# Wider catch-up products for late slots, and a rearranged output tail: row scaling split between two engines, verdict flag, output waits

A Trainium2 kernel in raw Bass, reviewed for correctness before it was run.

## The reference

~~~python
import numpy as np
import jax
import jax.numpy as jnp
def _softmax(x, axis=-1):
    return jax.nn.softmax(x, axis=axis)
def _gelu(x):
    return jax.nn.gelu(x, approximate=True)
def _silu(x):
    return jax.nn.silu(x)
def _sigmoid(x):
    return jax.nn.sigmoid(x)
def _layernorm(x, axis=-1, eps=1e-05):
    m = jnp.mean(x, axis=axis, keepdims=True)
    v = jnp.var(x, axis=axis, keepdims=True)
    return (x - m) / jnp.sqrt(v + eps)
def _scatter_add(tgt, idx, src, axis=0):
    return tgt.at[idx].add(src)
def _segment_sum(src, seg, n):
    return jax.ops.segment_sum(src, seg, n)
kernel_name = 'mk_adj_resnorm_d2_adj_r2_a623fd'
def setup_inputs(seed: int=0):
    np.random.seed(seed)
    _w = jnp.asarray
    def _rec_inputs():
        import jax
        import jax.numpy as jnp
        _gk = jax.random.key(seed)
        x = -0.000929 + 1 * jax.random.normal(jax.random.fold_in(_gk, 1), (8192, 64), jnp.float32)
        _a = jax.random.bernoulli(jax.random.fold_in(_gk, 2), 0.000488281, (8192, 8192))
        _a = jnp.logical_or(_a, jnp.swapaxes(_a, -1, -2))
        _a = jnp.logical_or(_a, jnp.eye(8192, dtype=bool))
        _af = _a.astype(jnp.float32)
        adj = _af
        return (x, adj)
    x, adj = _rec_inputs()
    def _L0_gnn_setup():
        import jax, jax.numpy as jnp
        import numpy as np
        N, D_IN, D_OUT = (8192, 64, 64)
        AVG_DEG = 32.0
        L2_EPS = 1e-12
        key = jax.random.key(seed)
        kx, ka, kw, kb = jax.random.split(key, 4)
        X = jax.random.normal(kx, (N, D_IN), dtype=jnp.float32)
        adj = (jax.random.uniform(ka, (N, N)) < AVG_DEG / N).astype(jnp.float32)
        bound = 1.0 / np.sqrt(2 * D_IN)
        W = jax.random.uniform(kw, (2 * D_IN, D_OUT), dtype=jnp.float32, minval=-bound, maxval=bound)
        b = jax.random.uniform(kb, (D_OUT,), dtype=jnp.float32, minval=-bound, maxval=bound)
        return {'X': X, 'adj': adj, 'W': W, 'b': b}
    _L0_gnn_all = _L0_gnn_setup()
    _L0_gnn_in = {k: v for k, v in _L0_gnn_all.items() if k in ('W', 'b')}
    del _L0_gnn_all
    def _L1_gnn_setup():
        import jax, jax.numpy as jnp
        import numpy as np
        N = 8192
        F = 64
        O = 64
        key = jax.random.key(seed)
        k1, k2, k3 = jax.random.split(key, 3)
        features = jax.random.normal(k1, (N, F), dtype=jnp.float32)
        adj = jax.random.uniform(k2, (N, N), dtype=jnp.float32)
        W = jax.random.normal(k3, (O, 2 * F), dtype=jnp.float32)
        return {'features': features, 'adj': adj, 'W': W}
    _L1_gnn_all = _L1_gnn_setup()
    _L1_gnn_in = {k: v for k, v in _L1_gnn_all.items() if k in ('W',)}
    del _L1_gnn_all
    return {'x': x, 'adj': adj, 'L0_gnn_W': _L0_gnn_in['W'], 'L0_gnn_b': _L0_gnn_in['b'], 'L1_gnn_W': _L1_gnn_in['W']}
def reference(x, adj, L0_gnn_W, L0_gnn_b, L1_gnn_W):
    import jax
    import jax.numpy as jnp
    def _L0_gnn_ref(X, adj, W, b):
        import jax, jax.numpy as jnp
        import numpy as np
        N, D_IN, D_OUT = (8192, 64, 64)
        AVG_DEG = 32.0
        L2_EPS = 1e-12
        deg = jnp.clip(jnp.sum(adj, axis=1, keepdims=True) + 1.0, 1.0, None)
        h_neigh = (adj @ X + X) / deg
        concat = jnp.concatenate([X, h_neigh], axis=1)
        z = concat @ W + b
        out = jax.nn.relu(z)
        norm = jnp.linalg.norm(out, axis=1, keepdims=True)
        return out / jnp.maximum(norm, L2_EPS)
    def _L1_gnn_ref(features, adj, W):
        import jax, jax.numpy as jnp
        import numpy as np
        N = 8192
        F = 64
        O = 64
        deg = jnp.sum(adj, axis=1, keepdims=True)
        neigh = adj @ features / (deg + 1.0)
        data = jnp.concatenate([features, neigh], axis=-1)
        return data @ W.T
    x = _layernorm(x + _L0_gnn_ref(x, adj, L0_gnn_W, L0_gnn_b), axis=-1)
    x = _layernorm(x + _L1_gnn_ref(x, adj, L1_gnn_W), axis=-1)
    return x
_drawn_inputs = setup_inputs
def setup_inputs(seed=0):
    import zlib
    import numpy as np
    out = dict(_drawn_inputs(seed))
    spreads = {}
    factors = {'L0_gnn_b': 2.874}
    for name, (base, spread) in spreads.items():
        noise = np.random.default_rng([zlib.crc32(name.encode()), seed]).standard_normal(out[name].shape)
        drawn = base * np.exp(spread * noise) if base else spread * noise
        out[name] = jnp.asarray(drawn.astype(out[name].dtype))
    for name, factor in factors.items():
        out[name] = (out[name] * factor).astype(out[name].dtype)
    return out
~~~

## The kernel before

This version passed the check below.

Parts that the change does not touch are left out, as marked.

~~~python
from contextlib import ExitStack
import concourse.bass as bass
from concourse import mybir
F32 = mybir.dt.float32
F16 = mybir.dt.float16
BF16 = mybir.dt.bfloat16
FP8 = mybir.dt.float8e4
U8 = mybir.dt.uint8
U16 = mybir.dt.uint16
U32 = mybir.dt.uint32
I32 = mybir.dt.int32
ALU = mybir.AluOpType
ACT = mybir.ActivationFunctionType
AX_X = mybir.AxisListType.X
N = 8192
F = 64
P = 128
NB = N // P
CH = 2048
NC = N // CH
CB = CH // P
R = 6
BR = 4
NE = NB // BR
START = [0, 12, 20, 28, 36, 44, 52]
LAG = 4
NQ = len(START)
W = 8
HP = 2 * F
XW = HP + 1
GW = HP + XW
PK = P // 8
PKW = PK // 4
TG = 8
NA = 4
NV = NB // TG
VR = 6
BIT4 = 0x40404040
EPS = 1e-5
XS = 2.0 ** 11
GS = 2.0 ** 7
CS = 2 * XS
XSQ_MAX, XSQ_MIN = 1000.0, 2.0 ** -14
W_MAX = 7.9
ROUND = 8388608.0
def low(q):
    return max(0, START[q] - LAG)
def seg(slot):
    return max(q for q in range(NQ) if START[q] <= slot)
def row_seg(n):
    return seg(min(n + 1, NB - 1))
TAIL = low(NQ - 1)
WIDTH = [W] * (NQ - 1) + [NB - TAIL]
ROWS = [START[s + 1] - 1 for s in range(NQ - 1)] + [NB]
BASE = [sum(ROWS[t] * WIDTH[t] * PKW for t in range(s)) for s in range(NQ + 1)]
def piece(slot):
    q = seg(slot)
    end = START[q + 1] if q + 1 < NQ else NB
    j, steps = slot - START[q], end - START[q]
    return j * ROWS[q - 1] // steps, (j + 1) * ROWS[q - 1] // steps
PIECE = max(piece(n)[1] - piece(n)[0] for n in range(START[1], NB))
def turn(slot):
    return slot - START[1]
class Links:
    def __init__(self, eng, sem):
        self.eng, self.sem, self.n = eng, sem, 0
    def __call__(self, ins):
        self.n += 1
        ins.then_inc(self.sem, 1)
        self.eng.wait_ge(self.sem, self.n)
class LoopLinks:
    def __init__(self, eng, sem, settle, base):
        self.eng, self.sem, self.settle, self.base, self.n = eng, sem, settle, base, 0
    def __call__(self, ins):
        self.n += 1
        ins.then_inc(self.sem, 1)
        value = self.base + self.n
        if not isinstance(value, int):
# ... lines 79 to 83 left out
def gnn_kernel(nc, x, adj, w0, b0, w1, out):
    ctx = ExitStack()
    with ctx:
        def sb(name, shape, dt):
            return ctx.enter_context(nc.sbuf_tensor(name, shape, dt))
        def ps(name, shape, dt):
            return ctx.enter_context(nc.psum_tensor(name, shape, dt))
        def sem(name):
            return ctx.enter_context(nc.semaphore(name))
# ... lines 93 to 96 left out
        store = sb("store", [P, BASE[NQ]], U32)
        u_sb = sb("u_sb", [P, PIECE * W, P], FP8)
        xh = sb("xh", [P, NB, GW + 1], F16)
        xl = sb("xl", [P, NB, 2 * F], F32)
        agg = sb("agg", [P, 2, BR, GW], F32)
# ... lines 102 to 114 left out
        bad = sb("bad", [P, 4], F32)
        bad_i = sb("bad_i", [1, 1], I32)
        ident = sb("ident", [P, P], F32)
        id8 = sb("id8", [P, P], FP8)
# ... lines 119 to 171 left out
        s_ups = sem("s_ups")
        s_uadd = sem("s_uadd")
        s_mean = sem("s_mean")
        s_catps = sem("s_catps")
# ... lines 176 to 194 left out
        s_o_dve = sem("s_o_dve")
        s_out = [sem(f"s_out{i}") for i in range(4)]
        s_bad = sem("s_bad")
        s_badps = sem("s_badps")
        s_flag = sem("s_flag")
        s_dve = sem("s_dve")
        s_pool = sem("s_pool")
# ... lines 202 to 211 left out
        def lows(n):
            return low(row_seg(n))
        agg_flat = agg[:, :, :, :].rearrange("p a k f -> p (a k f)")
        hs_flat = half_sum[:, :, :].rearrange("p n c -> p (n c)")
# ... lines 216 to 223 left out
        GQ = NB // BR
# ... lines 225 to 246 left out
            eng.wait_ge(s_const, 1)
        def if_bad(eng, general):
            eng.wait_ge(s_flag, 1)
            verdict = eng.value_load(bad_i[0:1, 0:1], min_val=0, max_val=P)
            with eng.If(verdict != 0):
                for i in range(4):
                    eng.wait_ge(s_out[i], 16 * NV // 4)
                general()
        block = ctx.enter_context(nc.Block())
        @block.sync
        def _(sp):
            for n in range(NB):
                for c in range(NC):
                    t = n * NC + c
                    if t >= R:
                        sp.wait_ge(s_e, t - R + 1)
                        sp.wait_ge(s_half, t - R + 1)
                    sp.dma_start(a_in[:, t % R, :], adj_v[n, :, c * CH:(c + 1) * CH]).then_inc(s_in[t % R], 16)
            for g in range(NV):
                if g < NA:
                    sp.wait_ge(s_o, g + 1)
                else:
                    sp.wait_ge(s_o_dve, g - NA + 1)
                sp.dma_start(out_g[g, :, :, :], o_sb[:, g % 4, :, :]).then_inc(s_out[g % 4], 16)
            for i in range(4):
                sp.wait_ge(s_out[i], 16 * NV // 4)
            def general_sp():
                sp.sem_inc(g_out, 16)
                for q in range(NC):
                    sp.dma_start(g_feat[:, q * CB:(q + 1) * CB, 0:F], x_v[:, q * CB:(q + 1) * CB, :]).then_inc(g_x, 16)
                for layer in range(2):
                    with sp.Fori(0, NB) as n:
                        for c in range(NC):
                            sp.wait_ge(g_tps, n * GQ + (layer * NB * GQ + 1))
                            sp.dma_start(a_in[:, c, :], adj_v[bass.ds(n, 1), :, c * CH:(c + 1) * CH]
                                         .rearrange("a p c -> (a p) c")).then_inc(g_in[c], 16)
                with sp.Fori(0, NE) as e:
                    sp.wait_ge(g_o, e + 1)
                    sp.dma_start(out_v[bass.ds(e, 1), :, :, :].rearrange("a p k f -> (a p) k f"),
                                 o_sb[:, 0, 0:BR, :]).then_inc(g_out, 16)
                sp.wait_ge(g_out, 16 * NE + 16)
            if_bad(sp, general_sp)
        @block.tensor
        def _(pe):
            def pack_chunk(n, c):
                pe.wait_ge(s_e, n * NC + c + 1)
                if c % 2 == 0 and n:
                    pe.wait_ge(s_pk, (n - 1) * 2 + c // 2 + 1)
                for b in range(CB):
                    at = ((c % 2) * CB + b) * PK
                    last = nc.tensor.matmul(p_ps[:, c // 2, at:at + PK], e8[:, c, b * P:(b + 1) * P],
                                            pow_bf[:, :], start=True, stop=True)
                last.then_inc(s_pps, 1)
            def sum_quarter(n, i):
                if i % 2 == 0:
                    pe.wait_ge(s_t, n * 2 + i // 2 + 1)
                if i == 0 and n >= 2:
                    pe.wait_ge(s_agg, n - 1)
                if n == 0:
                    pe.wait_ge(s_xlo, i + 1)
                for b in range(i * CB, (i + 1) * CB):
                    at = 0 if b < lows(n) else HP
                    last = nc.tensor.matmul(s_ps[:, n % 2, at:GW], t_sb[:, b, :], xh[:, b, at:GW],
                                            start=(b == 0), stop=False)
                if i == 3:
                    last = nc.tensor.matmul(s_ps[:, n % 2, HP:GW], id8[:, :], xh[:, n, HP:GW],
                                            start=False, stop=True)
                if i % 2:
                    last.then_inc(s_sum, 1)
            def catch_up(n, half_of):
                q, (r0, r1) = seg(n), piece(n)
                if half_of == 0:
                    pe.wait_ge(s_u, turn(n) + 1)
                    if turn(n):
                        pe.wait_ge(s_uadd, turn(n))
                half = (r1 - r0 + 1) // 2
                for r in (range(half), range(half, r1 - r0))[half_of]:
                    for b in range(W):
                        for part in range(2):
                            last = nc.tensor.matmul(u_rows[:, r, 0:F], u_sb[:, r * W + b, :],
                                                    xh[:, low(q - 1) + b, part * F:(part + 1) * F],
                                                    start=(b + part == 0), stop=(b + part == W))
                    if r == r1 - r0 - 1:
                        last.then_inc(s_ups, 1)
            def transpose_cat(e):
                pe.wait_ge(s_mean, e + 1)
                if e:
                    pe.wait_ge(s_ht, e)
                for k in range(BR):
                    last = nc.tensor.transpose(c_ps[:, k, :], xl[:, e * BR + k, :], ident[:, :])
                last.then_inc(s_catps, 1)
            def dense_products(src, w, bias):
                for k in range(BR):
                    last = nc.tensor.matmul(z_flat[:, k * F:(k + 1) * F], src[:, k, :], w[:, :],
                                            start=True, stop=not bias)
                    if bias:
                        last = nc.tensor.matmul(z_flat[:, k * F:(k + 1) * F], ones_f[0:1, :], b0_sb[0:1, :],
                                                start=False, stop=True)
                return last
            def dense(e):
                pe.wait_ge(s_catt, e + 1)
                if e:
                    pe.wait_ge(s_acc, e)
                if e == 0:
                    pe.wait_ge(s_b0, 1)
                nc.tensor.matmul(z_flat[:, 0:BR * F], ones_bf[:, :], b0_rows[:, :, :].rearrange("p k f -> p (k f)"),
                                 start=True, stop=False)
                for k in range(BR):
                    last = nc.tensor.matmul(z_flat[:, k * F:(k + 1) * F], cat_t[:, k, :], w0_sb[:, :],
                                            start=False, stop=(k == BR - 1))
                last.then_inc(s_zps, 1)
            def transpose_h(e):
                pe.wait_ge(s_hn, e + 1)
                for k in range(BR):
                    last = nc.tensor.transpose(c_ps[0:F, k, :], h_sb[:, k, :], ident[:, :])
                last.then_inc(s_htps, 1)
            def dense_h(e):
# ... lines 364 to 366 left out
                for k in range(BR):
                    last = nc.tensor.matmul(z_ps[:, k, :], h_t[:, k, :], w2_sb[:, :], start=True, stop=True)
                last.then_inc(s_gps, 1)
            def tail_sums(j):
                pe.wait_ge(s_v, j + 1)
                if j >= 3:
                    pe.wait_ge(s_vadd, j - 2)
                at = TAIL + (j // NV) * W
                for r in range(TG):
                    for b in range(W):
                        if j < NV:
                            last = nc.tensor.matmul(v_ps[j % 3][:, r, :], v_sb[:, j % VR, r * W + b, :],
                                                    xh[:, at + b, 0:HP], start=(b == 0), stop=(b == W - 1))
                            continue
                        for part in range(2):
                            last = nc.tensor.matmul(v_ps[j % 3][:, r, 0:F], v_sb[:, j % VR, r * W + b, :],
                                                    xh[:, at + b, part * F:(part + 1) * F],
                                                    start=(b + part == 0), stop=(b + part == W))
                last.then_inc(s_vps, 1)
            def general_pe():
                for t in (g_tps, g_use, g_catps):
                    pe.sem_inc(t, 1)
                for layer in range(2):
                    w, bias = ((w0_sb, True), (w1_sb, False))[layer]
                    def transpose_group(n, g):
# ... lines 392 to 395 left out
                        for b in range(BR):
                            col = (g * BR + b) * P
                            last = nc.tensor.transpose(tf_ps[g % 2][:, b, :],
                                                       a_in[:, col // CH, col % CH:col % CH + P], ident[:, :])
                        last.then_inc(g_tps, 1)
                    pe.wait_ge(g_ready, layer * NE + 1)
                    with pe.Fori(0, NB) as n:
# ... lines 403 to 405 left out
                        for g in range(GQ):
# ... lines 407 to 409 left out
                            for b in range(BR):
                                last = nc.tensor.matmul(s_ps[:, 0, 0:F + 1], g_t[:, g % 2, b, :],
                                                        g_feat[:, g * BR + b, :],
                                                        start=(g == 0 and b == 0), stop=(g == GQ - 1 and b == BR - 1))
                            last.then_inc(g_use, 1)
                    with pe.Fori(0, NE) as e:
                        b = e + layer * NE
                        pe.wait_ge(g_cat, b + 1)
                        for k in range(BR):
                            last = nc.tensor.transpose(c_ps[:, k, :], cat[:, k, :], ident[:, :])
                        last.then_inc(g_catps, 1)
                        pe.wait_ge(g_catt, b + 1)
# ... lines 422 to 430 left out
            for n in range(NB):
# ... lines 432 to 434 left out
                for c in range(NC):
# ... lines 436 to 438 left out
                    if n == START[seg(n)] and n and c == 0:
                        pe.wait_ge(s_glo, low(seg(n)) // BR)
                    if n:
                        sum_quarter(n - 1, c)
# ... lines 443 to 451 left out
            pe.wait_ge(s_agg, NB)
            pe.wait_ge(s_uadd, NB - START[1])
            tail_sums(0)
            transpose_cat(e)
# ... lines 456 to 466 left out
            for j in range(NV, 2 * NV):
                tail_sums(j)
                if j == NV + 4:
                    pe.wait_ge(s_bad, 1)
                    nc.tensor.matmul(c_ps[0:1, 0, 0:1], bad[:, 0:1], ones_f[:, 0:1], start=True,
                                     stop=True).then_inc(s_badps, 1)
            if_bad(pe, general_pe)
        @block.scalar
        def _(act):
# ... lines 476 to 501 left out
            def take_cat(e):
# ... lines 503 to 505 left out
                nc.scalar.copy(cat_t[:, :, :].rearrange("p k i -> p (k i)"),
                               c_ps[:, :, :].rearrange("p k i -> p (k i)")).then_inc(s_catt, 1)
            def take_z(e):
                act.wait_ge(s_zps, e + 1)
# ... lines 510 to 513 left out
            def take_h(e):
# ... lines 515 to 517 left out
                nc.scalar.copy(h_t[:, :, :].rearrange("p k i -> p (k i)"),
                               c_ps[0:F, :, :].rearrange("p k i -> p (k i)")).then_inc(s_ht, 1)
            def take_g(e):
                act.wait_ge(s_gps, e + 1)
# ... lines 522 to 526 left out
            def squares(g):
                act.wait_ge(s_vadd, NV + g + 1)
                if g >= 4:
                    act.wait_ge(s_fvar, g - 3)
# ... lines 531 to 539 left out
            def general_act():
                act.sem_inc(g_tsb, 1)
                for layer in range(2):
# ... lines 543 to 550 left out
                    with act.Fori(0, NE) as e:
                        b = e + layer * NE
                        act.wait_ge(g_catps, b + 2)
                        nc.scalar.copy(cat_t[:, :, :], c_ps[:, :, :]).then_inc(g_catt, 1)
                        act.wait_ge(g_zps, b + 1)
                        nc.scalar.activation(r_sb[:, :, :].rearrange("p k i -> p (k i)"), z_flat[:, 0:BR * F],
# ... lines 557 to 559 left out
            nc.scalar.copy(w2_sb[:, 0:F], c_ps[0:F, 2, 0:F])
            nc.scalar.copy(w2_sb[:, F:2 * F], c_ps[0:F, 1, 0:F]).then_inc(s_w1, 1)
            for n in range(NB):
                e, k = n // BR - 1, n % BR
# ... lines 564 to 595 left out
            take_g(e)
            for g in range(NV - 1):
                squares(g)
                if 1 <= g <= NA:
                    finish(g - 1)
            if_bad(act, general_act)
        @block.vector
        def _(dve):
# ... lines 604 to 607 left out
            for g in range(6, -1, -1):
                link(nc.vector.scalar_tensor_tensor(out=pow_f[:, :], in0=pow_f[:, :], scalar=2.0,
                                                    in1=ident[:, g * PK:(g + 1) * PK], op0=ALU.mult, op1=ALU.add))
            nc.vector.tensor_scalar(id8[:, :], ident[:, :], 2.0, None, ALU.mult, saturate=False)
            nc.vector.tensor_copy(pow_bf[:, :], pow_f[:, :]).then_inc(s_pow, 1)
            link(nc.vector.memset(xh[:, :, 2 * HP:GW], XS))
            def split_x(q):
                dve.wait_ge(s_xhi, q + 1)
# ... lines 616 to 619 left out
            def guard_x(q):
                cols = slice(q * CB, (q + 1) * CB)
                link(nc.vector.tensor_tensor(scratch, x_in[:, cols, :], x_in[:, cols, :], ALU.mult))
                link(nc.vector.tensor_reduce(xsq[:, cols], scratch, AX_X, ALU.add))
            def centre_w(w, rows, one):
                if one:
                    link(nc.vector.tensor_tensor(w[0:F, :], w[0:F, :], ident[0:F, 0:F], ALU.add))
                link(nc.vector.tensor_reduce(small[0:rows, 0, 0:1], w, AX_X, ALU.add))
                link(nc.vector.tensor_scalar(small[0:rows, 0, 0:1], small[0:rows, 0, 0:1], 1.0 / F, None, ALU.mult))
                link(nc.vector.tensor_tensor(w, w, small[0:rows, 0, 0:1].to_broadcast([rows, F]), ALU.subtract))
# ... lines 630 to 640 left out
            def bias():
# ... lines 642 to 644 left out
                for i in range(3):
                    link(nc.vector.tensor_copy(b0_part[:, :], b0_rest[:, :]))
                    link(nc.vector.tensor_copy(b0_one[:, :], b0_part[:, :]))
                    link(nc.vector.scalar_tensor_tensor(out=b0_sum[:, :], in0=b0_one[:, :], scalar=ident[0:3, i:i + 1],
                                                        in1=b0_sum[:, :], op0=ALU.mult, op1=ALU.add))
                    link(nc.vector.tensor_tensor(b0_rest[:, :], b0_rest[:, :], b0_one[:, :], ALU.subtract))
                nc.vector.tensor_copy(b0_rows[:, :, :], b0_sum[:, :].unsqueeze(1).to_broadcast([3, BR, F])
# ... lines 652 to 659 left out
            def unpack_planes(plane, src):
                for g in range(8):
                    op, by = (ALU.logical_shift_left, 6 - g) if g < 7 else (ALU.logical_shift_right, 1)
                    ins = nc.vector.tensor_scalar(plane(g), src, by, BIT4, op, ALU.bitwise_and)
                return ins
            def unpack(n, h):
                dve.wait_ge(s_pk, n * 2 + h + 1)
                if n:
                    dve.wait_ge(s_sum, (n - 1) * 2 + h + 1)
                half = slice(h * NB // 2, (h + 1) * NB // 2)
                dst = words(t_sb[:, half, :])
                unpack_planes(lambda g: dst[:, :, g * PKW:(g + 1) * PKW],
                              pk_w[:, n % 2, :].rearrange("p (b w) -> p b w", w=PKW)[:, half, :]).then_inc(s_t, 1)
            def unpack_piece(n):
                q, (r0, r1) = seg(n), piece(n)
                dve.wait_ge(s_store, r1)
                if turn(n):
                    dve.wait_ge(s_ups, turn(n))
                dst = words(u_sb[:, 0:(r1 - r0) * W, :])
                unpack_planes(lambda g: dst[:, :, g * PKW:(g + 1) * PKW],
                              stored(q - 1, r0, r1 - r0).rearrange("p (b w) -> p b w", w=PKW)).then_inc(s_u, 1)
            def add_piece(n):
                r0, r1 = piece(n)
                dve.wait_ge(s_ups, turn(n) + 1)
                dve.wait_ge(s_acc, (r1 - 1) // BR + 1)
                if turn(n):
                    dve.wait_ge(s_uadd, turn(n))
                rows = acc[:, r0:r1, :]
                nc.vector.tensor_tensor(rows, u_rows[:, 0:r1 - r0, 0:F], rows, ALU.add).then_inc(s_uadd, 1)
            def mean(e):
                rows = slice(e * BR, (e + 1) * BR)
                dve.wait_ge(s_agg, (e + 1) * BR)
                par = e % 2
                link(nc.vector.tensor_copy(dcol[:, rows], agg[:, par, :, 2 * HP:GW].rearrange("p k o -> p (k o)")))
                link(nc.vector.reciprocal(small[:, 0, :], dcol[:, rows]))
                link(nc.vector.tensor_tensor(s_sb[:, :, :], agg[:, par, :, HP:HP + F], agg[:, par, :, HP + F:2 * HP],
                                             ALU.add))
                nc.vector.tensor_tensor(acc[:, rows, :], s_sb[:, :, :], bc(small[:, 0, :], BR),
                                        ALU.mult).then_inc(s_mean, 1)
            def norm(e):
                dve.wait_ge(s_r, e + 1)
                for k in range(BR):
                    ins = nc.vector.scalar_tensor_tensor(out=q_sb[:, k, :], in0=r_sb[:, k, :], scalar=1.0,
                                                         in1=r_sb[:, k, :], op0=ALU.mult, op1=ALU.mult,
                                                         accum_out=small[:, 1, k:k + 1])
                link(ins)
                nc.vector.tensor_scalar(small[:, 1, :], small[:, 1, :], 1e-24, None, ALU.max).then_inc(s_var, 1)
            def residual(e):
                dve.wait_ge(s_root, e * 2 + 1)
                for k in range(BR):
                    ins = nc.vector.scalar_tensor_tensor(out=y_sb[:, k, :], in0=r_sb[:, k, :],
                                                         scalar=small[:, 2, k:k + 1], in1=x_in[:, e * BR + k, :],
                                                         op0=ALU.mult, op1=ALU.add, accum_out=small[:, 3, k:k + 1])
                link(ins)
                link(nc.vector.tensor_scalar(small[:, 4, :], small[:, 3, :], 1.0 / F, None, ALU.mult))
                for k in range(BR):
                    ins = nc.vector.scalar_tensor_tensor(out=q_sb[:, k, :], in0=y_sb[:, k, :],
                                                         scalar=small[:, 4, k:k + 1], in1=y_sb[:, k, :],
                                                         op0=ALU.subtract, op1=ALU.mult,
                                                         accum_out=small[:, 5, k:k + 1])
                link(ins)
                nc.vector.tensor_scalar(small[:, 5, :], small[:, 5, :], 1.0 / F, EPS, ALU.mult,
                                        ALU.add).then_inc(s_var, 1)
            def normalise(e):
                dve.wait_ge(s_root, e * 2 + 2)
                if e:
                    dve.wait_ge(s_htps, e)
                for k in range(BR):
                    ins = nc.vector.tensor_scalar(h_sb[:, k, :], y_sb[:, k, :], small[:, 4, k:k + 1],
                                                  small[:, 6, k:k + 1], ALU.subtract, ALU.mult)
                ins.then_inc(s_hn, 1)
            def low_part(e):
                rows = slice(e * BR, (e + 1) * BR)
# ... lines 733 to 735 left out
            def begin_acc(e):
                par = e % 2
                known = [k for k in range(BR) if lows(e * BR + k)]
                if known:
                    ks = slice(known[0], BR)
                    link(nc.vector.tensor_tensor(s_sb[:, ks, :], agg[:, par, ks, 0:F], agg[:, par, ks, F:HP], ALU.add))
                for k in range(BR):
                    n = e * BR + k
                    if k in known:
                        ins = nc.vector.scalar_tensor_tensor(out=acc[:, n, :], in0=z_ps[:, k, F:2 * F],
                                                             scalar=dcol[:, n:n + 1], in1=s_sb[:, k, :],
                                                             op0=ALU.mult, op1=ALU.add)
                    else:
                        ins = nc.vector.tensor_scalar(acc[:, n, :], z_ps[:, k, F:2 * F], dcol[:, n:n + 1], None,
                                                      ALU.mult)
                ins.then_inc(s_acc, 1)
            def unpack_tail(j):
                g, i = j % NV, j // NV
                if j >= VR:
                    dve.wait_ge(s_vps, j - VR + 1)
# ... lines 756 to 760 left out
            def add_tail(j):
                dve.wait_ge(s_vps, j + 1)
                if j >= NV:
                    dve.wait_ge(s_vadd, j)
                rows = acc[:, (j % NV) * TG:(j % NV + 1) * TG, :]
                ins = nc.vector.tensor_tensor(rows, v_ps[j % 3][:, :, 0:F], rows, ALU.add)
                if j < NV:
                    link(ins)
                    ins = nc.vector.tensor_tensor(rows, v_ps[j % 3][:, :, F:HP], rows, ALU.add)
                ins.then_inc(s_vadd, 1)
            def variance(g):
                rows = slice(g * TG, (g + 1) * TG)
                dve.wait_ge(s_sq, g + 1)
                link(nc.vector.tensor_reduce(fvar[:, 1, rows], sqf[:, g % 4, :, :], AX_X, ALU.add))
                nc.vector.scalar_tensor_tensor(out=fvar[:, 1, rows], in0=fvar[:, 1, rows], scalar=1.0 / F,
                                               in1=fvar[:, 0, rows], op0=ALU.mult, op1=ALU.add).then_inc(s_fvar, 1)
            def last_variance():
                rows = slice(NB - TG, NB)
                dve.wait_ge(s_vadd, 2 * NV)
                dve.wait_ge(s_fvar, NV - 4)
                for n in range(NB - TG, NB):
                    ins = nc.vector.scalar_tensor_tensor(out=sqf[:, (NV - 1) % 4, n % TG, :], in0=acc[:, n, :], scalar=1.0,
                                                         in1=acc[:, n, :], op0=ALU.mult, op1=ALU.mult,
                                                         accum_out=fvar[:, 1, n:n + 1])
                link(ins)
                nc.vector.scalar_tensor_tensor(out=fvar[:, 1, rows], in0=fvar[:, 1, rows], scalar=1.0 / F,
                                               in1=fvar[:, 0, rows], op0=ALU.mult, op1=ALU.add).then_inc(s_fvar, 1)
            def scale_rows(g):
                rows = slice(g * TG, (g + 1) * TG)
                dve.wait_ge(s_froot, g + 1)
                dve.wait_ge(s_out[g % 4], 16)
                nc.vector.tensor_tensor(o_sb[:, g % 4, :, :], acc[:, rows, :], bc(fvar[:, 1, rows], TG),
                                        ALU.mult).then_inc(s_o_dve, 1)
            def verdict():
                dve.wait_ge(s_half, NB * NC)
                tmp = u_sb[:, :, :].rearrange("p b i -> p (b i)").bitcast(F32)
                r_hs, sums, want = tmp[:, 0:NB * NC], tmp[:, NB * NC:NB * NC + NB], tmp[:, NB * NC + NB:NB * NC + 2 * NB]
                link(nc.vector.tensor_scalar(r_hs, hs_flat, ROUND, None, ALU.add))
                link(nc.vector.tensor_scalar(r_hs, r_hs, ROUND, None, ALU.subtract))
                link(nc.vector.tensor_tensor(r_hs, r_hs, hs_flat, ALU.not_equal))
                link(nc.vector.tensor_reduce(bad[:, 0:1], r_hs, AX_X, ALU.max))
                link(nc.vector.tensor_reduce(sums, half_sum[:, :, :], AX_X, ALU.add))
                link(nc.vector.tensor_scalar(want, dcol[:, :], 1.0 / CS, -1.0, ALU.mult, ALU.add))
                link(nc.vector.scalar_tensor_tensor(out=sums, in0=want, scalar=127.0, in1=sums, op0=ALU.mult,
                                                    op1=ALU.not_equal))
                link(nc.vector.tensor_reduce(bad[:, 2:3], sums, AX_X, ALU.max))
                link(nc.vector.tensor_scalar(sums, xsq[:, :], XSQ_MAX, None, ALU.is_gt))
                link(nc.vector.tensor_scalar(want, xsq[:, :], XSQ_MIN, None, ALU.is_lt))
                link(nc.vector.tensor_tensor(sums, sums, want, ALU.max))
                link(nc.vector.tensor_reduce(bad[:, 3:4], sums, AX_X, ALU.max))
                link(nc.vector.tensor_scalar(bad[:, 1:2], bad[:, 1:2], W_MAX * W_MAX, None, ALU.is_gt))
                link(nc.vector.tensor_reduce(sums[:, 0:1], bad[:, :], AX_X, ALU.max))
                nc.vector.tensor_copy(bad[:, 0:1], sums[:, 0:1]).then_inc(s_bad, 1)
            for n in range(NB):
                e, k = n // BR - 1, n % BR
# ... lines 816 to 870 left out
            normalise(e)
            unpack_tail(6)
            add_tail(3)
            unpack_tail(7)
            add_tail(4)
            low_part(e)
            begin_acc(e)
            add_tail(5)
            unpack_tail(8)
            add_tail(6)
            unpack_tail(9)
            dve.wait_ge(s_acc, NE)
            add_tail(7)
            link(nc.vector.tensor_scalar(fvar[:, 0, :], dcol[:, :], 2 * GS / CS, None, ALU.mult))
            link(nc.vector.scalar_tensor_tensor(out=fvar[:, 0, :], in0=fvar[:, 0, :], scalar=EPS, in1=fvar[:, 0, :],
                                                op0=ALU.mult, op1=ALU.mult))
            unpack_tail(10)
            unpack_tail(11)
            verdict()
            for g in range(NV):
                if g >= 4:
                    variance(g - 1)
                if g >= NA + 2:
                    scale_rows(g - 2)
                add_tail(NV + g)
                if g < 4:
                    unpack_tail(g + 12)
                if 1 <= g < 4:
                    variance(g - 1)
            last_variance()
            scale_rows(NV - 2)
            scale_rows(NV - 1)
            dve.wait_ge(s_badps, 1)
            nc.vector.tensor_copy(bad_i[0:1, 0:1], c_ps[0:1, 0, 0:1]).then_inc(s_flag, 1)
            def general_dve():
                MEAN1, FINISH1, FINISH2 = 5, 9, 5
                gl = LoopLinks(dve, s_dve, settle, link.n)
                gb = link.n
                sm = g_small
                def mean1_steps(total, deg, rows, scale):
                    gl(nc.vector.tensor_scalar(degp1[:, bass.ds(rows, BR)], deg, scale, 1.0, ALU.mult, ALU.add))
                    gl(nc.vector.reciprocal(rdeg2[:, bass.ds(rows, BR)], degp1[:, bass.ds(rows, BR)]))
                    gl(nc.vector.tensor_scalar(sm[:, 1, :], degp1[:, bass.ds(rows, BR)], 1.0, None, ALU.max))
                    gl(nc.vector.reciprocal(sm[:, 2, :], sm[:, 1, :]))
                    gl(nc.vector.scalar_tensor_tensor(out=nsum[:, :, :], in0=total, scalar=scale,
                                                      in1=cat[:, :, 0:F], op0=ALU.mult, op1=ALU.add))
                    return nc.vector.tensor_tensor(cat[:, :, F:2 * F], nsum[:, :, :], bc(sm[:, 2, :], BR), ALU.mult)
                def centre(src):
                    gl(nc.vector.tensor_reduce(sm[:, 5, :], src, AX_X, ALU.add))
                    gl(nc.vector.tensor_scalar(sm[:, 5, :], sm[:, 5, :], 1.0 / F, None, ALU.mult))
                    gl(nc.vector.tensor_tensor(y_sb[:, :, :], src, bc(sm[:, 5, :], BR), ALU.subtract))
                def variances(y):
                    gl(nc.vector.tensor_tensor(q_sb[:, :, :], y, y, ALU.mult))
                    gl(nc.vector.tensor_reduce(sm[:, 6, :], q_sb[:, :, :], AX_X, ALU.add))
                    nc.vector.tensor_scalar(sm[:, 6, :], sm[:, 6, :], 1.0 / F, EPS, ALU.mult,
                                            ALU.add).then_inc(g_var, 1)
                dve.sem_inc(g_took, 1)
                dve.wait_ge(g_x, 16 * NC)
                nc.vector.memset(g_feat[:, :, F:F + 1], 1.0).then_inc(g_ready, 1)
                for layer in range(2):
# ... lines 931 to 937 left out
                    with dve.Fori(0, NE) as e:
# ... lines 939 to 955 left out
                        if layer == 0:
                            gl(nc.vector.tensor_tensor(q_sb[:, :, :], r_sb[:, :, :], r_sb[:, :, :], ALU.mult))
                            gl(nc.vector.tensor_reduce(sm[:, 3, :], q_sb[:, :, :], AX_X, ALU.add))
                            nc.vector.tensor_scalar(sm[:, 3, :], sm[:, 3, :], 1e-24, None, ALU.max).then_inc(g_var, 1)
                            dve.wait_ge(g_root, e * 2 + 1)
                            gl(nc.vector.tensor_tensor(y_sb[:, :, :], r_sb[:, :, :], bc(sm[:, 4, :], BR), ALU.mult))
                            gl(nc.vector.tensor_tensor(r_sb[:, :, :], y_sb[:, :, :], cat[:, :, 0:F], ALU.add))
                            centre(r_sb[:, :, :])
                            variances(y_sb[:, :, :])
# ... lines 965 to 980 left out
        def _(pool):
# ... lines 982 to 994 left out
            def keep(n):
                pool.wait_ge(s_pk, n * 2 + 2)
                for s in range(row_seg(n), NQ):
                    at = low(s) * PKW
                    ins = nc.gpsimd.tensor_copy(stored(s, n, 1), pk_w[:, n % 2, at:at + WIDTH[s] * PKW])
                ins.then_inc(s_store, 1)
            def final_root(g):
                pool.wait_ge(s_fvar, g + 1)
# ... lines 1003 to 1030 left out
def kernel(**inputs):
# ... lines 1032 to 1037 left out
    for name in ("x", "adj", "L0_gnn_W", "L0_gnn_b", "L1_gnn_W"):
        a = _np.ascontiguousarray(inputs[name])
        arrays[f"in_{name}"] = a
        args.append(nc.dram_tensor(f"in_{name}", a.shape, _mybir.dt.from_np(a.dtype), kind="ExternalInput").ap())
    res = nc.dram_tensor("out_h", (N, F), _mybir.dt.float32, kind="ExternalOutput").ap()
# ... lines 1043 to 1046 left out
~~~

## The change

From slot 40 on, the catch-up products multiply each unpacked block by the high and low columns of `xh` in one 128-column matmul, instead of two 64-column matmuls that accumulate together. The vector engine then adds the two halves into `acc`. In the tail, the scalar engine scales only the first two output groups and the vector engine scales the other six. The bad-input flag is raised before the last tail addition, and the sync engine reads the verdict while the last stores are in flight, so these latencies overlap.

~~~diff
--- before.py
+++ after.py
@@ -31,9 +31,10 @@
 GW = HP + XW
 PK = P // 8
 PKW = PK // 4
 TG = 8
-NA = 4
+NA = 2
+PAIRS = 40
 NV = NB // TG
 VR = 6
 BIT4 = 0x40404040
 EPS = 1e-5
@@ -267,10 +268,8 @@
                     sp.wait_ge(s_o, g + 1)
                 else:
                     sp.wait_ge(s_o_dve, g - NA + 1)
                 sp.dma_start(out_g[g, :, :, :], o_sb[:, g % 4, :, :]).then_inc(s_out[g % 4], 16)
-            for i in range(4):
-                sp.wait_ge(s_out[i], 16 * NV // 4)
             def general_sp():
                 sp.sem_inc(g_out, 16)
                 for q in range(NC):
                     sp.dma_start(g_feat[:, q * CB:(q + 1) * CB, 0:F], x_v[:, q * CB:(q + 1) * CB, :]).then_inc(g_x, 16)
@@ -285,8 +284,10 @@
                     sp.dma_start(out_v[bass.ds(e, 1), :, :, :].rearrange("a p k f -> (a p) k f"),
                                  o_sb[:, 0, 0:BR, :]).then_inc(g_out, 16)
                 sp.wait_ge(g_out, 16 * NE + 16)
             if_bad(sp, general_sp)
+            for i in range(4):
+                sp.wait_ge(s_out[i], 16 * NV // 4)
         @block.tensor
         def _(pe):
             def pack_chunk(n, c):
                 pe.wait_ge(s_e, n * NC + c + 1)
@@ -321,8 +322,12 @@
                         pe.wait_ge(s_uadd, turn(n))
                 half = (r1 - r0 + 1) // 2
                 for r in (range(half), range(half, r1 - r0))[half_of]:
                     for b in range(W):
+                        if n >= PAIRS:
+                            last = nc.tensor.matmul(u_rows[:, r, :], u_sb[:, r * W + b, :],
+                                                    xh[:, low(q - 1) + b, 0:HP], start=(b == 0), stop=(b == W - 1))
+                            continue
                         for part in range(2):
                             last = nc.tensor.matmul(u_rows[:, r, 0:F], u_sb[:, r * W + b, :],
                                                     xh[:, low(q - 1) + b, part * F:(part + 1) * F],
                                                     start=(b + part == 0), stop=(b + part == W))
@@ -684,9 +689,13 @@
                 dve.wait_ge(s_acc, (r1 - 1) // BR + 1)
                 if turn(n):
                     dve.wait_ge(s_uadd, turn(n))
                 rows = acc[:, r0:r1, :]
-                nc.vector.tensor_tensor(rows, u_rows[:, 0:r1 - r0, 0:F], rows, ALU.add).then_inc(s_uadd, 1)
+                ins = nc.vector.tensor_tensor(rows, u_rows[:, 0:r1 - r0, 0:F], rows, ALU.add)
+                if n >= PAIRS:
+                    link(ins)
+                    ins = nc.vector.tensor_tensor(rows, u_rows[:, 0:r1 - r0, F:HP], rows, ALU.add)
+                ins.then_inc(s_uadd, 1)
             def mean(e):
                 rows = slice(e * BR, (e + 1) * BR)
                 dve.wait_ge(s_agg, (e + 1) * BR)
                 par = e % 2
@@ -787,9 +796,10 @@
                                                in1=fvar[:, 0, rows], op0=ALU.mult, op1=ALU.add).then_inc(s_fvar, 1)
             def scale_rows(g):
                 rows = slice(g * TG, (g + 1) * TG)
                 dve.wait_ge(s_froot, g + 1)
-                dve.wait_ge(s_out[g % 4], 16)
+                if g >= 4:
+                    dve.wait_ge(s_out[g % 4], 16)
                 nc.vector.tensor_tensor(o_sb[:, g % 4, :, :], acc[:, rows, :], bc(fvar[:, 1, rows], TG),
                                         ALU.mult).then_inc(s_o_dve, 1)
             def verdict():
                 dve.wait_ge(s_half, NB * NC)
@@ -891,18 +901,19 @@
                 if g >= 4:
                     variance(g - 1)
                 if g >= NA + 2:
                     scale_rows(g - 2)
+                if g == NV - 1:
+                    dve.wait_ge(s_badps, 1)
+                    nc.vector.tensor_copy(bad_i[0:1, 0:1], c_ps[0:1, 0, 0:1]).then_inc(s_flag, 1)
                 add_tail(NV + g)
                 if g < 4:
                     unpack_tail(g + 12)
                 if 1 <= g < 4:
                     variance(g - 1)
             last_variance()
             scale_rows(NV - 2)
             scale_rows(NV - 1)
-            dve.wait_ge(s_badps, 1)
-            nc.vector.tensor_copy(bad_i[0:1, 0:1], c_ps[0:1, 0, 0:1]).then_inc(s_flag, 1)
             def general_dve():
                 MEAN1, FINISH1, FINISH2 = 5, 9, 5
                 gl = LoopLinks(dve, s_dve, settle, link.n)
                 gb = link.n
~~~

## The check

The check is the build for the chip, then a run in the instruction-level simulator with its race detector on. The run must end, and the outputs must be finite and agree with the reference within bounds. The ways it can end:

A. it passes
B. a data race: two accesses to the same memory (SBUF, PSUM or DRAM) that nothing orders, a PSUM bank conflict among them
C. a semaphore race: a wait that different increments can meet, or an increment or clear that is not ordered with a wait and can change what the wait sees
D. deadlock or hang: instructions wait on each other for ever, whether the build finds the cycle, the simulator stops, or the run times out
E. NaN or inf turns up in an output or on the way
F. wrong values: finite, but they differ from the reference by more than the check allows
G. a read of memory that was never written or still holds another tile's data, or an access out of bounds
H. the build refuses the kernel: no space, an operand or instruction that the hardware rules do not allow, or a check of the builder such as low-precision accumulation
I. the chip stops the program with an error

## The review, before the run

**Catch-up matmuls.** For `n >= PAIRS` the output is `u_rows[:, r, :]` and the moving operand is `xh[:, low(q - 1) + b, 0:HP]`, which is 128 columns. The largest piece is 6 rows (43 rows over 8 steps). At 512 bytes a row, four rows fill a bank and none straddles one.

Each row's eight matmuls run from `start=(b == 0)` to `stop=(b == W - 1)` before the next row starts. A later start in the same bank therefore clears only the bits of finished rows. The `continue` leaves `last` set, so `s_ups` still fires once per slot.

The definition of `u_rows` is not shown. The old code slices it `0:F` in both places, as it does the 128-wide `v_ps`, so a 128-column view is very likely. If it had 64 columns, the build would refuse. This is the place that deserves the least trust.

**Adding the halves.** Columns `0:F` and `F:HP` now hold the high and low sums, and DVE adds both. `link(ins)` sits between the two in-place updates of `rows`. `s_uadd` moves to the second add, so its total stays 52, which matches `pe.wait_ge(s_uadd, NB - START[1])`. PE rewrites the banks only after `pe.wait_ge(s_uadd, turn(n))`, so both reads are covered. Matmul and add test the same `n`, so no unwritten column is read. The 24 extra links shift `link.n`, which the general path reads as its base.

**Split of the output groups, NA = 2.** ACT runs `finish(0)` and `finish(1)`. DVE runs `scale_rows(2..5)` at g = 4..7, then 6 and 7. SP waits for `s_o` at 1 and 2, then for `s_o_dve` at 1..6, matching six increments.

**`o_sb` slots.** Groups 2 and 3 are the first output users of slots 2 and 3, so dropping their wait is right; keeping it would deadlock, since no store has yet incremented `s_out[2]` or `s_out[3]`. Groups 4..7 still wait for `s_out[g % 4]` at 16. The second store on each semaphore is issued only after that wait, so the two sets of increments cannot mix.

**Inputs of `scale_rows`.** `scale_rows(2)` at g = 4 needs `s_froot` 3, hence `variance(2)`, which is issued at g = 3. Its `acc` rows come from `add_tail(10)`, and `add_tail(11)` has already waited for `s_vadd` 11. Groups 6 and 7 follow `last_variance()`, which waits for all 16 tail adds.

**Verdict flag.** At g = 7 DVE waits for `s_badps`. PE issues that matmul after `tail_sums(12)`, which needs `s_v` 13 (`unpack_tail(12)`, issued at g = 0), `s_vadd` 10 (`add_tail(9)`, g = 1) and `s_bad` (before the loop). DVE also passed `add_tail(14)` at g = 6, which needs `tail_sums(14)`, later in PE order. There is no cycle.

**Bank of `c_ps`.** The copy can now run beside `tail_sums(15)` writing `v_ps[0]`. The previous version already wrote `c_ps` at j = 12 with `add_tail(10..12)` possibly still reading all three `v_ps` tensors. It passed the race check, so the banks are distinct. Nothing else touches `c_ps` afterwards on the normal path.

**Sync engine.** The final `s_out` waits now follow `if_bad`. Its taken branch still waits for all four at 32 before the general code reuses buffers. On the normal path SP waits after the branch, so stores land before the end. Every verdict read of `bad_i` follows `s_flag`.

**Numerics.** The products are the same and only fp32 summation order changes. Scaling on DVE is the operation previously used for groups 4..7.

Chances: A 90%, B 3%, C 1%, D 2%, E 0.5%, F 1%, G 0.5%, H 1.5%, I 0.5%.
Forecast: A

## The result

The version passed the check. It also gave the right result on a Trainium2 chip.

## An earlier try

An earlier version of this change deadlocked:

~~~text
DeadlockException: Deadlock detected!
simulate(): machine quiescent with 45 timeline(s) still parked — deadlock:
  core 0 I-13777: parked on DeviceAcquire { device: Engine { engine: PE, component: WAIT_STAGE }, role: OTHER, parts: DeviceParts { mask: 65535, mode: 0 } }
  core 0 I-13777: parked on SemWait { wait: SyncWait { sync_type: semaphore, id: 146, ant_name: Some("s_vadd"), wait_mode: sem_ge_imm, wait_value: Some(13), wait_reg: None }, receive_overhead_ns: 29 }
  core 0 I-13778: parked on DeviceAcquire { device: Engine { engine: PE, component: WAIT_STAGE }, role: OTHER, parts: DeviceParts { mask: 65535, mode: 0 } }
  core 0 I-13779: parked on DeviceAcquire { device: Engine { engine: PE, component: WAIT_STAGE }, role: OTHER, parts: DeviceParts { mask: 65535, mode: 0 } }
  core 0 I-13780: parked on DeviceAcquire { device: Engine { engine: PE, component: WAIT_STAGE }, role: OTHER, parts: DeviceParts { mask: 65535, mode: 0 } }
  core 0 I-13781: parked on DeviceAcquire { device: Engine { engine: PE, component: WAIT_STAGE }, role: OTHER, parts: DeviceParts { mask: 65535, mode: 0 } }
[cut]
~~~

From that version to this one:

~~~diff
--- before.py
+++ after.py
@@ -791,19 +791,20 @@
                     ins = nc.vector.scalar_tensor_tensor(out=sqf[:, (NV - 1) % 4, n % TG, :], in0=acc[:, n, :], scalar=1.0,
                                                          in1=acc[:, n, :], op0=ALU.mult, op1=ALU.mult,
                                                          accum_out=fvar[:, 1, n:n + 1])
                 link(ins)
                 nc.vector.scalar_tensor_tensor(out=fvar[:, 1, rows], in0=fvar[:, 1, rows], scalar=1.0 / F,
                                                in1=fvar[:, 0, rows], op0=ALU.mult, op1=ALU.add).then_inc(s_fvar, 1)
             def scale_rows(g):
                 rows = slice(g * TG, (g + 1) * TG)
                 dve.wait_ge(s_froot, g + 1)
-                dve.wait_ge(s_out[g % 4], 16)
+                if g >= 4:
+                    dve.wait_ge(s_out[g % 4], 16)
                 nc.vector.tensor_tensor(o_sb[:, g % 4, :, :], acc[:, rows, :], bc(fvar[:, 1, rows], TG),
                                         ALU.mult).then_inc(s_o_dve, 1)
             def verdict():
                 dve.wait_ge(s_half, NB * NC)
                 tmp = u_sb[:, :, :].rearrange("p b i -> p (b i)").bitcast(F32)
                 r_hs, sums, want = tmp[:, 0:NB * NC], tmp[:, NB * NC:NB * NC + NB], tmp[:, NB * NC + NB:NB * NC + 2 * NB]
                 link(nc.vector.tensor_scalar(r_hs, hs_flat, ROUND, None, ALU.add))
                 link(nc.vector.tensor_scalar(r_hs, r_hs, ROUND, None, ALU.subtract))
                 link(nc.vector.tensor_tensor(r_hs, r_hs, hs_flat, ALU.not_equal))
~~~

## Which parts matter

Each of these was run through the same check:

- the change without its part at lines 289 to 325 (from `@block.tensor`) of the kernel before: read memory that it had not written, or went out of bounds ("RuntimeError: Attempt to read data for psum tensor u_ps (id: 3) accessed memory that's uninitialized")
- the change without its part at lines 688 to 688 (from `nc.vector.tensor_tensor(rows, u_rows[:, 0:r1 - r0, 0:F], rows, ALU.add`) of the kernel before: passed the check
- the change without its part at lines 895 to 904 (from `add_tail(NV + g)`) of the kernel before: passed the check

## Why

**The slot guard in `scale_rows`.** This place decides between hanging and running, and the earlier try settles it. The two versions differ only in `if g >= 4:` before `dve.wait_ge(s_out[g % 4], 16)`.

With `NA = 2`, DVE's first call is `scale_rows(2)`, in trip g = 4 and ahead of `add_tail(12)`. Without the guard, DVE waits there for `s_out[2]` at 16, before the multiply that raises `s_o_dve` for the first time. SP, at its own g = 2, waits in `sp.wait_ge(s_o_dve, g - NA + 1)` for the value 1. Only after that does it issue the first store that raises `s_out[2]`. DVE waits for SP and SP waits for DVE.

The printed PE line fits as a consequence. `pe.wait_ge(s_vadd, j - 2)` asks for 13 only at j = 15, and the thirteenth increment comes from `add_tail(12)`, behind the blocked DVE. The cut log shows no DVE or SP line, so that part of the cycle comes from code order.

With the guard, groups 2 and 3 are the first output users of their slots and need no wait. Groups 4 to 7 still wait for the first store of their slot. In the version before, DVE scaled only groups 4 to 7, so the same unconditional wait was sound.

**Wide products and wide reads.** `matmul(u_rows[:, r, :], ...)` and the second add over `F:HP` both depend on `n >= PAIRS`. With the matmul part left out (by its line range that run also lacks SP's moved final waits), the add reads columns that were never written, and the simulator stops on `u_ps`. That also shows the tensor has those columns: the slice is accepted and only its contents are missing.

**Order around the second add.** `link(ins)` separates the two updates of `rows`, since the second reads what the first wrote. `s_uadd` now rises on the second add. PE rewrites `u_rows` only after `pe.wait_ge(s_uadd, turn(n))`, and one increment per slot still gives 64 − 12 = 52. With the increment left on the first add, that wait would no longer cover the second read, and PE could overwrite the low columns while DVE reads them unless the DVE order in lines left out prevents it (not run).

**Numerics.** With the second add left out, the kernel still passed. The low-half sums from slots 40 to 63 are therefore too small for this check to see, and its pass does not prove that they are added correctly. That rests on the code: products `0:F` and `F:HP` of the same operands, each summed over eight blocks and then added in fp32.

**Verdict flag.** With the flag left at the end, the kernel also passed, so the move is not needed for correctness. At g = 7, `s_badps` depends on PE having passed `tail_sums(12)`, and `add_tail(14)` in the previous trip already needed `tail_sums(14)`. Moving the copy ahead of a tail step that PE's j = 12 position depends on would risk a cycle (not run).

**Store waits.** SP's final waits follow `if_bad`. The taken branch has its own waits for all four `s_out` before `general()`. No run isolates this move, and none shown establishes that the general branch was taken.

## On a chip

This version gave the right result on a Trainium2 chip. The Trainium skill's PSUM page says that a TensorE write and a VectorE read in one bank and quadrant at the same time raise an error and can corrupt data, so the flag copy from `c_ps` beside the last `tail_sums` relies on separate banks. Those allocations are in lines left out, so the separation rests on the passing runs and not on printed code.

## The review in hindsight

The forecast was right. The deciding step was in the paragraph on `o_sb` slots: "keeping it would deadlock, since no store has yet incremented `s_out[2]` or `s_out[3]`". The earlier try is exactly that case, and it hung.

The review gave least trust to the width of `u_rows`. The run without the matmul part closed that doubt, since `u_ps` was readable over `F:HP` and only uninitialised.

Its numerics paragraph is true as algebra but does not ask whether the check could see the low half at all. Leaving out the second add passed, so a slip there could have got through. That does not affect the forecast.

## What to carry to other kernels

When work moves from one engine to another, recount every slot-reuse wait from the first item the new engine handles. A wait that was sound for later items becomes a cycle if the first store it awaits is itself waiting for work that this engine issues only after that wait. When one condition widens a PSUM product and its read, check that both sides test the same condition and that the release semaphore rises on the last read. A pass does not show that a small correction term is right: here the check passed without it.
